# A change to a kernel

A Trainium2 kernel in Tile. Each change is traced through the code before it is run; then its result is given, and at the end why.

## The inputs

From the reference program:

~~~python
kernel_name = 'mk_flamingo_gated_d2_seqx_r4_493b93'
~~~

The reference program's inputs, by name, type and shape:

~~~text
x: float32 [4, 512, 512]
ctx_2048: float32 [4, 512, 512]
g_xattn: float32 [2]
g_ffn: float32 [2]
L0_xattn_wq: float32 [512, 512]
L0_xattn_bq: float32 [512]
L0_xattn_wkv: float32 [1024, 512]
L0_xattn_bkv: float32 [1024]
L0_xattn_wp: float32 [512, 512]
L0_xattn_bp: float32 [512]
L0_ffn_gate_w: float32 [512, 8]
L0_ffn_w1: float32 [8, 512, 448]
L0_ffn_w2: float32 [8, 448, 512]
L0_ffn_w3: float32 [8, 512, 448]
L0_ffn_sw1: float32 [512, 448]
L0_ffn_sw2: float32 [448, 512]
L0_ffn_sw3: float32 [512, 448]
L0_ffn_expert_bias: float32 [8]
L1_xattn_ln_w: float32 [512]
L1_xattn_ln_b: float32 [512]
L1_xattn_wq: float32 [2048, 512]
L1_xattn_wq_scale: float32 []
L1_xattn_q_in_scale: float32 [512]
L1_xattn_wqx: float32 [2048, 512]
L1_xattn_wqx_scale: float32 []
L1_xattn_qx_in_scale: float32 [512]
L1_xattn_wk: float32 [1024, 512]
L1_xattn_wk_scale: float32 []
L1_xattn_k_in_scale: float32 [512]
L1_xattn_wv: float32 [1024, 512]
L1_xattn_wv_scale: float32 []
L1_xattn_v_in_scale: float32 [512]
L1_xattn_w_kv_x: float32 [2048, 512]
L1_xattn_qln_w: float32 [128]
L1_xattn_qln_b: float32 [128]
L1_xattn_kln_w: float32 [128]
L1_xattn_kln_b: float32 [128]
L1_xattn_qxln_w: float32 [128]
L1_xattn_qxln_b: float32 [128]
L1_xattn_kxln_w: float32 [128]
L1_xattn_kxln_b: float32 [128]
L1_xattn_wproj: float32 [512, 4096]
L1_xattn_proj_w_scale: float32 []
L1_xattn_proj_in_scale: float32 []
L1_xattn_proj_smooth: float32 [4096]
L1_ffn_w_gate_up: float32 [2816, 512]
L1_ffn_w_down: float32 [512, 1408]
L1_ffn_norm_weight: float32 [512]
~~~

## The kernel

This version passes the check below. Parts that the changes do not touch are left out, as marked.

~~~python
import math
from contextlib import ExitStack
from functools import partial
import concourse.bass as bass
import concourse.tile as tile
from concourse import mybir
from concourse.bass import ts
from concourse.masks import make_identity
from concourse._compat import with_exitstack
F32 = mybir.dt.float32
BF = mybir.dt.bfloat16
F32R = mybir.dt.float32r
# ... lines 13 to 18 left out
PSUM = bass.MemoryType.PSUM
P = 128
B, S, D = 4, 512, 512
T = B * S
NT = T // P
TB = S // P
KC = D // P
# ... lines 26 to 28 left out
H0, DH0 = 16, 32
E, HID, HC = 8, 448, 112
NHC = HID // HC
SLOTS = (2 * T + E * (P - 1)) // P
# ... lines 33 to 35 left out
HP = 2 * HPG
F, FCH = 1408, 256
NF = F // P
_COLS = [
    ("bq", 4), ("bk", 4), ("ln_w", 4), ("ln_b", 4),
# ... lines 41 to 44 left out
_ROWS = [
# ... lines 46 to 49 left out
    out, at = {}, 0
# ... lines 51 to 55 left out
ROWS, NROWS = _offsets(_ROWS)
class Kernel:
    def __init__(self, ctx, tc, a, out):
        self.tc, self.nc, self.a, self.out = tc, tc.nc, a, out
        self.flip = 0
        nc = self.nc
        const = ctx.enter_context(tc.tile_pool(name="const", bufs=1))
        self.const = const
        self.small = ctx.enter_context(tc.tile_pool(name="small", bufs=4))
        self.x = const.tile([P, NT, D], F32, name="x_res")
        self.pcol = const.tile([P, NCOLS], F32, name="pcol_sb")
        self.rows = const.tile([P, NROWS], F32, name="rows_sb")
        nc.sync.dma_start(self.pcol, a["pcol"])
        nc.sync.dma_start(self.rows, a["rows"].partition_broadcast(P))
        self.ident = const.tile([P, P], F32, name="ident")
        make_identity(nc, self.ident)
        self.identb = const.tile([P, P], BF, name="identb")
        nc.vector.tensor_copy(self.identb, self.ident)
        self.ones = const.tile([P, P], F32, name="ones")
        nc.gpsimd.memset(self.ones, 1.0)
        self.neghalf = const.tile([P, 8], F32, name="neghalf")
        nc.gpsimd.memset(self.neghalf, -0.5)
        self.tg = const.tile([P, 4], F32, name="tg")
        nc.scalar.activation(self.tg, self.row("gates"), AF.Tanh)
    def col(self, name):
        lo, hi = COLS[name]
        return self.pcol[:, lo:hi]
    def row(self, name):
        lo, hi = ROWS[name]
        return self.rows[:, lo:hi]
    def evac(self, out, in_):
        self.flip ^= 1
        if self.flip:
            self.nc.vector.tensor_copy(out, in_)
        else:
            self.nc.scalar.copy(out, in_)
# ... lines 92 to 96 left out
    def layernorm(self, pairs):
        nc, n = self.nc, len(pairs)
        mv = self.small.tile([P, n, 2], F32, tag="ln_mv")
        for i, (_, src) in enumerate(pairs):
# ... lines 101 to 105 left out
        for i, (dst, src) in enumerate(pairs):
            nc.vector.tensor_scalar(
                dst, src, mv[:, i, 0:1], rstd[:, i : i + 1], ALU.subtract, ALU.mult
# ... lines 109 to 114 left out
        self.nc.vector.tensor_reduce(out, src, AX.X, ALU.max, apply_absolute_value=True)
# ... lines 116 to 124 left out
class Codes:
    def __init__(self, k, pool):
        nc = k.nc
        self.k, self.pool = k, pool
        lo, hi = COLS["q_in"][0], COLS["smooth"][1]
        self.rin = pool.tile([P, hi - lo], F32, name="r_in")
        nc.vector.reciprocal(self.rin, k.pcol[:, lo:hi])
    def place(self, i, dtype, name):
        return self.pool.tile([P, KC, S], dtype, tag=f"g_xq{i}", name=name)
class Ordered:
    def __init__(self, tc, engine):
        self.tc, self.engine = tc, engine
# ... lines 137 to 139 left out
class Beat:
    PLACES = (
        "begin", "gate", "weighed", "divide", "evacuate", "normal", "turned", "squares", "gated",
        "scores", "weigh", "project", "turn_in", "turn", "rest", "codes", "load",
    )
    def __init__(self):
        self.steps, self.loads = {}, {}
    def at(self, tick, place, step, busy=None):
        if busy is not None:
            self.loads[tick, busy] = self.loads.get((tick, busy), 0) + 1
        self.steps.setdefault(tick, {}).setdefault(self.PLACES.index(place), []).append(step)
    def load(self, tick, engine):
        return self.loads.get((tick, engine), 0)
    def run(self):
        for tick in range(min(self.steps), max(self.steps) + 1):
            while tick in self.steps and self.steps[tick]:
                place = min(self.steps[tick])
                for step in self.steps[tick].pop(place):
                    step()
def xattn_int8(k):
    nc, tc, a = k.nc, k.tc, k.a
    VE, AE, GE, PE, SY = (
        Ordered(tc, e) for e in (nc.vector, nc.scalar, nc.gpsimd, nc.tensor, nc.sync)
    )
    HG = KC
    UNIT = 16
    with ExitStack() as ctx:
        wpool = ctx.enter_context(tc.tile_pool(name="a_w", bufs=1))
        p1 = ctx.enter_context(tc.tile_pool(name="a_1", bufs=1))
        p2 = ctx.enter_context(tc.tile_pool(name="a_2", bufs=2))
# ... lines 170 to 178 stand in the diff
        ps_o = ctx.enter_context(tc.tile_pool(name="a_pso", bufs=1, space=PSUM))
        scale = 1.0 / math.sqrt(DH0)
        beat = Beat()
        at = beat.at
        behind = {VE: 0.0, AE: 0.0}
        def work(engine, us):
            behind[engine] += us
        def evac(out, in_, us):
            if behind[VE] < behind[AE]:
                work(VE, us)
                VE.tensor_copy(out, in_)
            else:
                work(AE, us)
                AE.copy(out, in_)
        wkvT = wpool.tile([P, KC, 2 * D], F32, name="wkvT")
        wkv = a["wkvT"].rearrange("(c p) o -> p c o", p=P)
        xs = a["x"].rearrange("(n p) d -> p n d", p=P)
        ctxTs = {}
        def load_x(b):
            SY.dma_start(k.x[:, ts(b, TB), :], xs[:, ts(b, TB), :])
        def load_ctx(b, chunks=((0, KC),)):
            ctxTs[b] = p2.tile([P, KC, S], F32, tag="a_ctxT", name=f"a_ctxT{b}")
            of = a["ctxT"][:, ts(b, S)].rearrange("(c p) t -> p c t", p=P)
            for c0, c1 in chunks:
                SY.dma_start(ctxTs[b][:, c0:c1], of[:, c0:c1])
                if b == 0:
                    SY.dma_start(wkvT[:, c0:c1, 0:D], wkv[:, c0:c1, 0:D])
        def spread(name):
            v = wpool.tile([P, D], F32, name=f"{name}_sb")
            SY.dma_start(v, a[name].partition_broadcast(P))
# ... lines 209 to 211 left out
        k.slots = tc.dram_tile([SLOTS * P, D], F32, name="slots_in")
        def clear_slot(n):
            SY.dma_start(k.slots[ts(n, P)], zero)
        def transposed(pool_tag, src, ic, name):
            pt = ps_m.tile([P, S], BF, tag="ps_m", name=name)
            for t in range(TB):
                PE.transpose(pt[:, ts(t, P)], src[:, t, ts(ic, P)], k.identb)
            return pt
        class Coded:
            def __init__(self, name):
                self.name = name
                self.s = wpool.tile([P, KC], F32, name=f"s_{name}")
                self.wT = wpool.tile([P, KC, D], BF, name=f"T_{name}")
            def load(self):
                self.ws = []
                for oc in range(KC):
                    w = p6.tile([P, D], F32, tag="a_tmp", name=f"raw_{self.name}{oc}")
                    SY.dma_start(w, a[self.name][ts(oc, P), :])
                    self.ws.append(w)
            def largest(self, oc):
                if oc == 0:
                    self.am = k.small.tile([P, KC], F32, tag="w_am", name="w_am")
                VE.tensor_reduce(
                    self.am[:, oc : oc + 1], self.ws[oc], AX.X, ALU.max,
                    apply_absolute_value=True,
                )
                work(VE, 0.7)
            def scales(self, codes):
# ... lines 240 to 242 left out
                self.codes = codes()
            def code(self, oc):
                GE.tensor_scalar(
                    self.ws[oc], self.ws[oc], self.r[:, oc : oc + 1], MAGIC, ALU.mult, ALU.add
                )
                GE.tensor_scalar(
                    self.codes[:, oc, :], self.ws[oc], -MAGIC, 1.0, ALU.add, ALU.mult
                )
            def turn(self, ic):
                self.pt = transposed("w", self.codes, ic, f"ptw_{self.name}{ic}")
            def turned(self, ic):
                evac(self.wT[:, ic, :], self.pt, 0.6)
        wq, wp = Coded("wq"), Coded("wp")
        bq = wpool.tile([P, KC], F32, name="bq_scaled")
        sp_row = wpool.tile([P, D], F32, name="sp_row")
        rowed = {}
        def scale_query():
            VE.tensor_scalar(wq.s, wq.s, scale, None, ALU.mult)
            VE.tensor_scalar(bq, k.col("bq"), scale, None, ALU.mult)
        def rows_of(cols):
            rowed["pb"] = pb = ps_m.tile([P, S], F32, tag="ps_m", name="rows")
            for t in range(TB):
                diag = k.small.tile([P, P], F32, tag="diag", name="diag")
                GE.tensor_scalar(diag, k.ident, cols[:, t : t + 1], 1.0, ALU.mult, ALU.mult)
                PE.matmul(pb[:, ts(t, P)], lhsT=k.ones, rhs=diag, start=True, stop=True)
        def codes8_place():
            return p2.tile([P, 2, KC, D], BF, tag="a_q4", name="codes_wq")[:, 0]
        def x_codes_place():
            return p1.tile([P, TB, D], BF, tag="a_xc", name="a_xc")
        class Batch:
            def __init__(self, b):
                self.b, self.oT = b, {}
            def begin(self):
                b = self.b
                self.ctxT = ctxTs.pop(b)
                self.v = p2.tile([P, TB, D], F32, tag="a_v", name=f"a_v{b}")
            def multiply_value(self, t, ic):
                if ic == 0:
                    self.pv = ps_m.tile([P, D], F32, tag="ps_m", name="pv")
                PE.matmul(
                    self.pv, lhsT=self.ctxT[:, ic, ts(t, P)], rhs=wkvT[:, ic, D : 2 * D],
                    start=(ic == 0), stop=(ic == KC - 1),
                )
            def value(self, t):
                VE.tensor_tensor(self.v[:, t, :], self.pv, bv, ALU.add)
                work(VE, 0.7)
            def stats(self, t):
# ... lines 290 to 303 left out
                work(VE, 1.0)
            def norm(self, t):
                mv, rstd = self.st.pop(t)
                self.xn[t] = xn = p6.tile([P, D], F32, tag="a_tmp", name=f"a_xn{self.b}_{t}")
                VE.tensor_scalar(
                    xn, k.x[:, self.b * TB + t, :], mv[:, 0:1], rstd, ALU.subtract, ALU.mult
# ... lines 310 to 313 left out
                work(VE, 1.4)
            def code(self, t):
                if t == 0:
                    self.xc = x_codes_place()
                one = slice(t, t + 1)
                xn = self.xn.pop(t)
                VE.tensor_scalar(
                    self.sx[:, one], self.am[:, one], 1.0 / 127.0, 1e-8, ALU.mult, ALU.max
                )
                VE.reciprocal(self.rx[:, one], self.sx[:, one])
                VE.tensor_scalar(xn, xn, self.rx[:, one], MAGIC, ALU.mult, ALU.add)
                VE.tensor_scalar(self.xc[:, t, :], xn, -MAGIC, None, ALU.add)
                work(VE, 1.3)
            def turn(self, ic):
                if ic == 0:
                    self.xcT = p1.tile([P, KC, S], BF, tag="a_xcT", name=f"a_xcT{self.b}")
                self.pt = transposed("x", self.xc, ic, "pt_xc")
            def turned(self, ic):
                evac(self.xcT[:, ic, :], self.pt, 0.6)
            def rows(self):
                rows_of(self.sx)
# ... lines 335 to 362 stand in the diff
                PE.matmul(
                    self.pk, lhsT=wkvT[:, ic, ts(self.oc, P)], rhs=self.batch.ctxT[:, ic, :],
# ... lines 365 to 375 stand in the diff
                    PE.matmul(
                        self.pq, lhsT=wq.wT[:, ic, ts(self.oc, P)],
                        rhs=self.batch.xcT[:, ic, :], start=(ic == 0), stop=(ic == KC - 1),
                    )
            def scale_query(self):
                self.qs = p6.tile([P, S], F32, tag="a_tmp", name="qs")
                VE.scalar_tensor_tensor(
                    self.qs, self.pq, wq.s[:, self.oc : self.oc + 1], self.batch.sx_row,
                    ALU.mult, ALU.mult,
# ... lines 385 to 402 stand in the diff
            def scores(h, qt):
                got = {}
# ... lines 405 to 411 stand in the diff
                    VE.tensor_reduce(nm, pss, AX.X, ALU.max, negate=True)
                    got["p"] = p4.tile([P, S], F32, tag="a_p", name="p")
                    n = oc * 4 + h
                    AE.activation(
                        got["p"], pss, AF.Exp, bias=nm,
# ... lines 417 to 423 stand in the diff
                            [P, TB, 2 * P], F32, tag="a_pT", name=f"a_pT{heads.name}_{h}_{qt}"
                        )
                    got["pt"] = pt = ps_t.tile([P, TB, P], F32, tag="ps_t", name="pt")
                    for c in range(TB):
                        PE.transpose(pt[:, c, :], got["p"][:, ts(c, P)], k.ident)
                def evacuate():
                    evac(pTs[h, qt // 2][:, :, ts(qt % 2, P)], got["pt"], 0.65)
                return score, turn, evacuate
            def begin():
                if oc == 0:
                    batch.sums = p2.tile([P, TB, H0], F32, tag="a_sums", name=f"a_sums{batch.b}")
                batch.oT[oc] = p5.tile([P, S], F32, tag="a_oT", name=f"a_oT{heads.name}")
            def weigh(half):
                got = {}
                def part(c):
                    if c == 0:
                        got["po"] = ps_o.tile([P, 2 * P], F32, tag="ps_o", name="po")
                    for c in (c, c + 1):
                        for h in range(4):
                            PE.matmul(
                                got["po"][ts(h, DH0)],
                                lhsT=batch.v[:, c, ts(oc * 4 + h, DH0)],
                                rhs=pTs[h, half][:, c, :], start=(c == 0), stop=(c == TB - 1),
                            )
                def evacuate():
                    evac(batch.oT[oc][:, ts(half, 2 * P)], got["po"], 0.4)
                return part, evacuate
            at(u, "begin", begin)
            for half in range(2):
                for h in range(4):
                    for q in range(2):
                        n = u + half * 8 + 2 * h + q
                        score, turn, evacuate = scores(h, half * 2 + q)
                        at(n, "scores", score)
                        at(n + 2, "turn", turn)
                        at(n + 3, "evacuate", evacuate)
                part, evacuate = weigh(half)
                n = u + half * 8 + 7
                at(n + 4, "weigh", partial(part, 0))
                at(n + 5, "weigh", partial(part, 2))
                at(n + 6, "normal", evacuate)
        def project(m, batch, qt):
            got = {}
            xt = k.x[:, batch.b * TB + qt, :]
            def turn_in():
                got["pt"] = pt = ps_m.tile([P, D], F32, tag="ps_m", name="pt_o")
                for c in range(KC):
                    PE.transpose(pt[:, ts(c, P)], batch.oT[c][:, ts(qt, P)], k.ident)
                got["rs"] = rs = k.small.tile([P, H0], F32, tag="a_rs", name="a_rs")
                VE.reciprocal(rs, batch.sums[:, qt, :])
            def divide():
                got["o"] = o = p6.tile([P, D], F32, tag="a_tmp", name="o")
                VE.tensor_tensor(
                    o.rearrange("p (h d) -> p h d", d=DH0),
                    got["pt"].rearrange("p (h d) -> p h d", d=DH0),
                    got["rs"][:, :, None].to_broadcast([P, H0, DH0]),
# ... lines 480 to 483 left out
                work(VE, 1.5)
            def code():
# ... lines 486 to 490 left out
                got["c8"] = c8 = p2.tile([P, D], BF, tag="a_oc", name="a_oc")
                VE.tensor_scalar(o, o, ro, MAGIC, ALU.mult, ALU.add)
                VE.tensor_scalar(c8, o, -MAGIC, None, ALU.add)
                work(VE, 1.3)
            def turn():
                got["pt"] = pt = ps_m.tile([P, D], BF, tag="ps_m", name="pt_c8")
                for c in range(KC):
                    PE.transpose(pt[:, ts(c, P)], got["c8"][:, ts(c, P)], k.identb)
            def turned():
                got["c8T"] = p2.tile([P, D], BF, tag="a_ocT", name="a_ocT")
                evac(got["c8T"], got["pt"], 0.6)
            def multiply():
                got["pp"] = pp = ps_m.tile([P, D], F32, tag="ps_m", name="pp")
                for c in range(KC):
                    PE.matmul(
                        pp, lhsT=got["c8T"][:, ts(c, P)], rhs=wp.wT[:, c, :],
                        start=(c == 0), stop=(c == KC - 1),
                    )
            def scaled():
                got["y"] = y = p6.tile([P, D], F32, tag="a_tmp", name="y")
                VE.scalar_tensor_tensor(y, got["pp"], got["so"], sp_row, ALU.mult, ALU.mult)
                GE.tensor_tensor(y, y, bp, ALU.add)
                work(VE, 0.7)
            def add():
                VE.scalar_tensor_tensor(xt, got["y"], k.tg[:, 0:1], xt, ALU.mult, ALU.add)
                work(VE, 0.7)
            at(m, "turn_in", turn_in)
            at(m + 1, "normal", divide)
# ... lines 519 to 527 stand in the diff
        wq.load()
        load_ctx(0, [(c, c + 1) for c in range(KC)])
        bv = spread("bv")
        SY.dma_start(wkvT[:, :, D : 2 * D], wkv[:, :, D : 2 * D])
        first.begin()
        groups = [Heads(batch, oc) for batch in batches for oc in range(HG)]
        for t in range(TB):
            first.stats(t)
        for oc in range(KC):
            wq.largest(oc)
        wq.scales(codes8_place)
        for oc in range(KC):
            wq.code(oc)
        scale_query()
# ... lines 542 to 577 stand in the diff
                g = b * HG + oc
# ... lines 579 to 618 stand in the diff
def moe(k, split, codes8, scratch, ffn):
    nc, tc, a = k.nc, k.tc, k.a
    with ExitStack() as ctx:
        p1 = ctx.enter_context(tc.tile_pool(name="m_1", bufs=1))
        p2 = ctx.enter_context(tc.tile_pool(name="m_2", bufs=2))
        p4 = ctx.enter_context(tc.tile_pool(name="m_4", bufs=4))
        p6 = ctx.enter_context(tc.tile_pool(name="m_6", bufs=7))
        ps = ctx.enter_context(tc.tile_pool(name="m_s", bufs=2))
        ps_m = ctx.enter_context(tc.tile_pool(name="m_psm", bufs=2, space=PSUM))
        ps_h = ctx.enter_context(tc.tile_pool(name="m_psh", bufs=4, space=PSUM))
        ps_o = ctx.enter_context(tc.tile_pool(name="m_pso", bufs=2, space=PSUM))
        rows_in = k.slots
        rows_out = tc.dram_tile([SLOTS * P, D], F32, name="slots_out")
        w13 = [
            p1.tile([P, KC, 2, HID], F32, tag=f"m_w13_{j}", name=f"m_w13_{j}") for j in range(2)
        ]
        w2 = [p1.tile([HC, NHC, D], F32, name=f"m_w2_{j}") for j in range(2)]
        def load_shared():
            nc.sync.dma_start(w13[1], a["sw13"])
            nc.sync.dma_start(w2[1], a["sw2"])
        gw = p1.tile([P, KC, E], F32, name="gate_w")
# ... lines 640 to 650 left out
        before = p1.tile([P, P], F32, name="before")
# ... lines 652 to 665 left out
        for b in range(B):
            k.layernorm([(xn[b][:, t, :], k.x[:, b * TB + t, :]) for t in range(TB)])
            for c in range(KC):
                pt = ps_m.tile([P, S], F32, tag="ps_m")
                for t in range(TB):
                    nc.tensor.transpose(pt[:, ts(t, P)], xn[b][:, t, ts(c, P)], k.ident)
                k.evac(xT[b][:, c, :], pt)
            pg = ps_m.tile([P, TB, E], F32, tag="ps_m")
# ... lines 674 to 679 left out
            k.evac(lg[:, ts(b, TB), :], pg)
        silus = []
        def shared(b):
            h = p6.tile([HC, NHC, S], F32, tag="m_big", name=f"m_h{b}")
            for m in range(NHC):
                pu = ps_h.tile([HC, S], F32, tag="ps_h")
                pw = ps_h.tile([HC, S], F32, tag="ps_h")
                for half, pp in enumerate((pu, pw)):
                    for c in range(KC):
                        nc.tensor.matmul(
                            pp, lhsT=w13[1][:, c, half, ts(m, HC)], rhs=xT[b][:, c, :],
# ... lines 691 to 703 left out
        def bc(col):
            return col[:, :, None].to_broadcast([P, NT, E])
# ... lines 706 to 712 left out
        nc.vector.tensor_tensor(sc, lg, bc(mx), ALU.subtract)
# ... lines 714 to 724 left out
        for r in range(2):
# ... lines 726 to 730 left out
            first = by_token(f"r_first{r}")
            nc.vector.tensor_reduce(first, at, AX.X, ALU.min)
            hot = by_expert(f"r_hot{r}")
            nc.vector.tensor_tensor(hot, at, bc(first), ALU.is_equal)
# ... lines 735 to 739 left out
        pt = ps_m.tile([P, 2, NT, E], F32, tag="ps_m", name="r_counts")
# ... lines 741 to 743 left out
        src = 0
# ... lines 745 to 758 left out
        src = 0
# ... lines 760 to 778 left out
        for r, hot in enumerate(hots):
# ... lines 780 to 790 left out
        def at_rows(of, r, n):
            return bass.IndirectOffsetOnAxis(ap=where[r][:, n : n + 1], axis=0)
        scatters = []
        for n in range(NT):
            for r in range(2):
# ... lines 796 to 802 left out
                tc.declare_no_dep(scatters[-1], group="scatter", reason="rows are distinct")
# ... lines 804 to 807 left out
        def load(s):
            e = got["e", s] = nc.values_load(
                owners[:, s : s + 1], engines=(mybir.EngineType.SP,), min_val=0, max_val=E - 1,
                skip_runtime_bounds_check_because="it is at most E - 1 by construction",
            )
            got["new", s] = None if s < 2 else e != got["e", s - 2]
            nc.sync.dma_start(w13[s % 2], a["w13"][e], cond=got["new", s])
        def load_rows(s):
            work = p6.tile([P, 4, D], F32, tag="m_big", name=f"m_work{s}")
            rows = nc.scalar.dma_start(work[:, 0, :], rows_in[ts(s, P), :])
            for scatter in scatters:
                tc.add_manual_dep(
                    rows.ins, scatter.name,
# ... lines 821 to 823 left out
            tc.add_manual_dep(
                rows.ins, silus[B * NHC - NHC - 1].name,
# ... lines 826 to 828 left out
                reason="order of ScalarE's queue",
            )
            got["work", s] = work
        def load_down(s):
            nc.sync.dma_start(w2[s % 2], a["w2"][got["e", s]], cond=got["new", s])
        def turn_in(s):
            work = got["work", s]
            pt = ps_m.tile([P, KC, P], F32, tag="ps_m")
            for c in range(KC):
                nc.tensor.transpose(pt[:, c, :], work[:, 0, ts(c, P)], k.ident)
            k.evac(work[:, 1, :].rearrange("p (c t) -> p c t", c=KC), pt)
        def up(s):
            work, w = got["work", s], w13[s % 2]
            pu = ps_h.tile([P, HID], F32, tag="ps_h")
            pw = ps_h.tile([P, HID], F32, tag="ps_h")
            for c in range(KC):
                for half, pp in enumerate((pu, pw)):
                    nc.tensor.matmul(
                        pp, lhsT=work[:, 1, ts(c, P)], rhs=w[:, c, half, :],
                        start=(c == 0), stop=(c == KC - 1),
                    )
            nc.scalar.activation(work[:, 2, 0:HID], pu, AF.Silu)
            nc.vector.tensor_tensor(work[:, 2, 0:HID], work[:, 2, 0:HID], pw, ALU.mult)
        def turn_hidden(s):
            work = got["work", s]
            pt = ps_m.tile([P, NHC, P], F32, tag="ps_m")
            for m in range(NHC):
                nc.tensor.transpose(pt[:HC, m, :], work[:, 2, ts(m, HC)], k.ident)
            k.evac(work[:HC, 3, :].rearrange("p (c t) -> p c t", c=NHC), pt[:HC])
        def down(s):
            work, w = got.pop(("work", s)), w2[s % 2]
            po = ps_o.tile([P, D], F32, tag="ps_o")
            for m in range(NHC):
                nc.tensor.matmul(
                    po, lhsT=work[:HC, 3, ts(m, P)], rhs=w[:, m, :],
# ... lines 864 to 867 left out
            nc.scalar.dma_start(rows_out[ts(s, P), :], y)
# ... lines 869 to 880 left out
        for s in range(2):
            load(s)
            load_down(s)
        turn_in(0)
        up(0)
        turn_in(1)
        for s in range(SLOTS):
# ... lines 888 to 890 left out
            if s + 2 < SLOTS:
                load(s + 2)
                turn_in(s + 2)
# ... lines 894 to 909 left out
        for j, name in enumerate(("kxln_w", "kxln_b")):
            nc.vector.tensor_scalar(
                kaff[:, j : j + 1], k.col(name), 1.0 / math.sqrt(D1), None, ALU.mult
            )
        VE, AE, GE, PE = (Ordered(tc, e) for e in (nc.vector, nc.scalar, nc.gpsimd, nc.tensor))
        beat = Beat()
        at = beat.at
# ... lines 917 to 919 left out
        def fetch(m, n):
            ys = []
            def gather():
                for r in range(2):
                    y = p4.tile([P, D], F32, tag="m_row", name=f"m_got{n}_{r}")
                    tc.keep_in_program_order(
                        nc.gpsimd.indirect_dma_start(y, None, rows_out, at_rows(where, r, n))
# ... lines 927 to 934 left out
            at(m, "codes", gather)
            at(m + 2, "codes", add)
# ... lines 937 to 942 left out
        def context(n, i, b, t):
# ... lines 944 to 946 left out
            def multiply():
                got["pk"] = pk = ps_h.tile([P, 2 * 2, D1], F32, tag="ps_h", name="m_pk")
                for c in range(KC):
                    PE.matmul(
                        pk, lhsT=ctxT[b][:, c, ts(t, P)], rhs=ws[i][:, c, :],
                        start=(c == 0), stop=(c == KC - 1),
                    )
            def squares():
                junk = ps.tile([P, D1], F32, tag="s_raw")
                ss = k.small.tile([P, 2], F32, tag="g_ss")
                for h in range(2):
                    AE.activation(
                        junk, got["pk"][:, h, :], AF.Square, accum_out=ss[:, h : h + 1]
                    )
                AE.activation(ss, ss, AF.Identity, scale=1.0 / D1, bias=eps)
                got["rstd"] = k.small.tile([P, 2], F32, tag="g_rstd", name="m_rstd")
                GE.tensor_tensor(got["rstd"], ss, k.neghalf[:, :2], ALU.pow)
                AE.copy(kv[:, 1], got["pk"][:, 2:4, :])
            def norm():
                VE.tensor_tensor(
                    hn, got["pk"][:, 0:2, :],
                    got["rstd"][:, :, None].to_broadcast([P, 2, D1]), ALU.mult,
                )
            def turn():
# ... lines 971 to 977 left out
            at(n, "project", multiply)
            at(n + 1, "squares", squares)
            at(n + 2, "normal", norm)
            at(n + 2, "turn", turn)
            at(n + 3, "normal", evacuate)
            at(n + 3, "load", lambda: nc.sync.dma_start(scratch["kx"][b, i, t], kv))
        units = [(i, b, t) for i in range(NP) for b in range(B) for t in range(TB)]
        for n, unit in enumerate(units):
            context(n, *unit)
        for b in range(1, B):
            at(b - 1, "load", partial(load_context, b))
        for i in range(1, NP):
            at(16 * i - 11, "load", partial(load_weights, i))
            for c in range(KC):
                at(16 * i - 6 + c, "rest", partial(centre, i, c))
        first = [codes8.place(i, F32R, f"g_xq{i}_0") for i in range(4)]
# ... lines 994 to 1004 left out
        def norm(t, part):
# ... lines 1006 to 1008 left out
            if part:
                mv, rstd = got["st", t]
                src = k.x[:, t, :] if part == 1 else xn
                VE.tensor_scalar(xn, src, mv[:, 0:1], rstd, ALU.subtract, ALU.mult)
            if part < 2:
                got["st", t] = stats(xn if part else k.x[:, t, :])
        def turn(c):
# ... lines 1016 to 1018 left out
        def affine(c):
            got["ln"] = lnT = ps.tile([P, S], F32, tag="s_hl", name="m_ln")
            VE.tensor_scalar(
                lnT, got["pt"], k.col("ln_w")[:, c : c + 1], k.col("ln_b")[:, c : c + 1],
                ALU.mult, ALU.add,
            )
        def code(c, i):
            j = i * KC + c
            y = p2.tile([P, S], BF, tag="f_y")
            VE.tensor_scalar(y, got["ln"], codes8.rin[:, j : j + 1], FP8_MAX, ALU.mult, ALU.min)
            VE.tensor_scalar(y, y, -FP8_MAX, None, ALU.max)
            e = p2.tile([P, S], U16, tag="f_e")
            c2 = p2.tile([P, S], BF, tag="f_c")
# ... lines 1032 to 1035 left out
            GE.tensor_tensor(first[i][:, c, :], t, c2, ALU.subtract)
        for n in range(TB):
            fetch(2 + 2 * n, n)
            for part in range(3):
                at(5 + 3 * n + part, "codes", partial(norm, n, part))
        for n in range(TB, NT):
            fetch(19 + 3 * (n - TB), n)
        for c in range(KC):
            m = 20 + 9 * c
            at(m, "turn_in", partial(turn, c))
            at(m + 1, "normal", partial(affine, c))
            for i in range(4):
                at(m + 1 + 2 * i, "codes", partial(code, c, i))
        beat.run()
        return first
def centred(k, w, heads):
    nc = k.nc
    wv = w.rearrange("p (h d) -> p h d", d=D1)
    m = k.small.tile([P, heads], F32, tag="s_mean")
    nc.vector.tensor_reduce(m, wv, AX.X, ALU.add)
    nc.vector.tensor_scalar(m, m, -1.0 / D1, None, ALU.mult)
    nc.vector.tensor_tensor(wv, wv, m[:, :, None].to_broadcast([P, heads, D1]), ALU.add)
def split_weights(k):
# ... lines 1059 to 1066 left out
    def scaled(out, raw, name, c):
        nc.vector.tensor_scalar(out, raw, k.col(name)[:, c : c + 1], None, ALU.mult)
    def halves(pool, raw, to):
        hl = pool.tile([P, 2, 512], F32R, tag="s_hl")
        nc.scalar.copy(hl[:, 0, :], raw)
        nc.gpsimd.tensor_tensor(hl[:, 1, :], raw, hl[:, 0, :].bitcast(F32), ALU.subtract)
        nc.sync.dma_start(to, hl.bitcast(F32))
# ... lines 1074 to 1077 left out
    def query(name, i, c, pool):
        raw = fetch(pool, a[f"w_{name}"][i, :, c, :])
        scaled(raw, raw, f"{name}_in", c)
        centred(k, raw, HP)
        halves(pool, raw, s[name][i, :, c])
    def key_value(i, c, pool):
        raw = fetch(pool, a["w_kv"][i, :, c, :])
        scaled(raw[:, 0:256], raw[:, 0:256], "k_in", c)
        scaled(raw[:, 256:512], raw[:, 256:512], "v_in", c)
        centred(k, raw[:, 0:256], 2)
        halves(pool, raw, s["kv"][i, :, c])
    def project(i, src, h, pool):
        halves(pool, fetch(pool, a["w_proj"][i, src, h]), s["proj"][i, src, h])
    steps = []
    for i in range(NP):
        for name in ("q", "qx"):
            steps += [partial(query, name, i, c) for c in range(KC)]
        steps += [partial(key_value, i, c) for c in range(KC)]
        steps += [partial(project, i, src, h) for src in range(2) for h in range(HP)]
    return s, steps
def attend_and_feed(k, scratch, codes8, sources, ffn):
    nc, tc, a = k.nc, k.tc, k.a
    VE, AE, GE, PE = (Ordered(tc, e) for e in (nc.vector, nc.scalar, nc.gpsimd, nc.tensor))
    UNIT = HP * TB
    with ExitStack() as ctx:
        p1 = ctx.enter_context(tc.tile_pool(name="g_1", bufs=1))
        p2 = ctx.enter_context(tc.tile_pool(name="g_2", bufs=2))
        p3 = ctx.enter_context(tc.tile_pool(name="g_3", bufs=3))
        p4 = ctx.enter_context(tc.tile_pool(name="g_4", bufs=4))
        p6 = ctx.enter_context(tc.tile_pool(name="g_6", bufs=6))
        p13 = ctx.enter_context(tc.tile_pool(name="g_13", bufs=13))
        sm4 = ctx.enter_context(tc.tile_pool(name="g_sm", bufs=4))
        ps_p = ctx.enter_context(tc.tile_pool(name="g_psp", bufs=2, space=PSUM))
        ps_s = ctx.enter_context(tc.tile_pool(name="g_pss", bufs=2, space=PSUM))
        ps_t = ctx.enter_context(tc.tile_pool(name="g_pst", bufs=2, space=PSUM))
        ps_w = ctx.enter_context(tc.tile_pool(name="g_psw", bufs=1, space=PSUM))
        ps_o = ctx.enter_context(tc.tile_pool(name="g_pso", bufs=1, space=PSUM))
# ... lines 1115 to 1121 left out
        ):
# ... lines 1123 to 1126 left out
            nc.vector.tensor_scalar(
                aff[name][:, 0:1], k.col(f"{ln}_w"), k.row(ws), gain, ALU.mult, ALU.mult
            )
            nc.vector.tensor_scalar(aff[name][:, 1:2], k.col(f"{ln}_b"), gain, None, ALU.mult)
# ... lines 1131 to 1135 left out
        at = beat.at
        def coded(y, out):
            VE.tensor_scalar(y, y, -FP8_MAX, None, ALU.max)
            e = p2.tile([P, S], U16, tag="f_e")
            c = p2.tile([P, S], BF, tag="f_c")
            VE.tensor_scalar(e, y.bitcast(U16), 0x7F80, None, ALU.bitwise_and)
            VE.tensor_scalar(c, e.bitcast(BF), 2.0**-6, 1.5 * 2.0**20, ALU.max, ALU.mult)
            t = p2.tile([P, S], F32, tag="g_ct")
            GE.tensor_tensor(t, y, c, ALU.add)
            GE.tensor_tensor(out, t, c, ALU.subtract)
        def scaled(src, j):
            y = p2.tile([P, S], BF, tag="f_y")
            VE.tensor_scalar(y, src, rin[:, j : j + 1], FP8_MAX, ALU.mult, ALU.min)
            return y
        def load_w(of, got, key, parts):
            got[key] = []
            for n, part in enumerate(parts):
# ... lines 1153 to 1155 left out
                got[key].append(w)
        def project_in(u0, ticks, b, i, src, sources):
# ... lines 1158 to 1160 left out
            def begin():
                of["q"] = p2.tile([P, HP, S], F32, tag="g_qT", name=f"g_qT{tag}")
                of["k"] = p2.tile([P, 2, S], F32, tag="g_kT", name=f"g_kT{tag}")
            def begin_v():
                of["v"] = p2.tile([P, TB, 2 * D1], F32, tag="g_v", name=f"g_v{tag}")
            at(u0, "begin", begin)
            at(u0 + 5, "begin", begin_v)
            w = scratch[name][i]
            at(u0 + ticks["load_q"], "load", partial(
                load_w, f"q{tag}", of, "wq",
                [w[:, c, half] for c in range(KC) for half in range(2)],
            ))
            def normalise(ps, heads, kind, got):
                junk = p2.tile([P, D1], F32, tag="g_sq")
                ss = sm4.tile([P, heads], F32, tag=f"g_ss{heads}")
                for h in range(heads):
                    AE.activation(junk, ps[:, h, :], AF.Square, accum_out=ss[:, h : h + 1])
                AE.activation(ss, ss, AF.Identity, scale=ws2[kind], bias=eps)
                got["rstd"] = sm4.tile([P, heads], F32, tag=f"g_rstd{heads}", name=f"g_rstd{heads}")
                GE.tensor_tensor(got["rstd"], ss, k.neghalf[:, :heads], ALU.pow)
            def product(m, t, heads, kind):
                got = {}
                def multiply():
                    got["ps"] = pq = ps_p.tile([P, heads, D1], F32, tag="ps_p", name="ps_p")
                    if heads == HP:
                        x = sources[1 if src else 0]
                        parts = [(c, of["wq"][2 * c + half]) for c in range(KC) for half in range(2)]
                    else:
                        x = sources[2]
                        parts = [(c, of["wk"][c][:, half]) for c in range(KC) for half in range(2)]
# ... lines 1191 to 1201 left out
                def turn():
# ... lines 1203 to 1205 left out
                def evacuate():
                    w, bias = aff[kind][:, 0:1], aff[kind][:, 1:2]
# ... lines 1208 to 1239 left out
            else:
# ... lines 1241 to 1246 left out
                def value(m, t):
                    got = {}
                    def multiply():
                        got["ps"] = pv = ps_p.tile([P, 2, D1], F32, tag="ps_p", name="ps_p")
                        for c in range(KC):
                            for half in range(2):
                                PE.matmul(
                                    pv, lhsT=sources[3][:, c, ts(t, P)],
                                    rhs=of["wv"][c][:, half],
                                    start=(c == 0 and half == 0),
                                    stop=(c == KC - 1 and half == 1),
                                )
                    def evacuate():
                        vt = of["v"][:, t, :].rearrange("p (h d) -> p h d", d=D1)
                        AE.activation(vt, got["ps"], AF.Copy, scale=k.row("wv_s"))
                    at(m, "project", multiply)
                    at(m + 1, "squares", evacuate)
# ... lines 1264 to 1267 left out
        def attend(u0, ticks_out, b, i, src, of):
            codes, pTs, wp = {}, {}, []
            def load():
                for h in range(HP):
                    w = p4.tile([P, 2, 512], F32R, tag="g_wp", name=f"g_wp{b}_{i}_{src}_{h}")
                    nc.sync.dma_start(w.bitcast(F32), scratch["proj"][i, src, h])
                    wp.append(w)
            at(u0 + UNIT, "load", load)
            def scores(n, h, qt):
                got = {}
                def score():
                    pss = ps_s.tile([P, S], F32, tag="ps_s")
                    PE.matmul(
                        pss, lhsT=of["q"][:, h, ts(qt, P)], rhs=of["k"][:, h // HPG, :],
# ... lines 1282 to 1292 left out
                def turn():
                    if qt % 2 == 0:
                        pTs[h, qt // 2] = p3.tile(
# ... lines 1296 to 1310 left out
            def weigh(n, h):
# ... lines 1312 to 1325 left out
                def first():
                    got["y"] = scaled(got["po"], j)
                def rest():
                    codes[h] = p6.tile([P, S], F32R, tag="g_cq", name=f"g_cq{b}_{i}_{src}{h}")
# ... lines 1330 to 1332 left out
            def project_out(m, t):
                got = {}
                def multiply():
# ... lines 1336 to 1355 left out
        def tokens(u0, b):
# ... lines 1357 to 1374 left out
            def turn(c):
# ... lines 1376 to 1384 left out
            def code(c, i):
# ... lines 1386 to 1406 left out
        def feed(t0, b, t, box):
# ... lines 1408 to 1414 left out
            def enter():
                got["sm"] = sm4.tile([P, 24], F32, tag="t_sm", name=f"t_sm{n}")
                if last:
                    got["work"] = codes8.pool.tile(
# ... lines 1419 to 1422 left out
                else:
                    if t == 0:
                        box["work"] = p1.tile([P, 2048], F32, tag="g_xn", name=f"t_work{b}")
                    got["work"], got["xn"] = box["work"], ffn.xt
                    src = ffn.xt if t else k.x[:, 0, :]
                work = got["work"]
# ... lines 1429 to 1433 left out
            def col(j, m=1):
                return got["sm"][:, j : j + m]
# ... lines 1436 to 1440 left out
            def normal():
# ... lines 1442 to 1469 left out
            def turn_in():
# ... lines 1471 to 1501 left out
            def largest():
# ... lines 1503 to 1555 left out
        of = project_in(0, by_src[0], *units[0], sources)
        xq = sources
        for n, (b, i, src) in enumerate(units):
# ... lines 1559 to 1567 left out
            after = units[n + 2][2] if n + 2 < len(units) else 1
# ... lines 1569 to 1577 left out
class Ffn:
    def __init__(self, k):
        tc, const = k.tc, k.const
        self.k = k
        self.mid = tc.dram_tile([NT, P, D], F32, name="x_mid")
        self.codes = tc.dram_tile([P, KC * 2 * F + NF * D], F8, name="ffn_codes")
        self.inv_g = const.tile([P, 1], F32, name="inv_g")
        self.inv_dg = const.tile([P, 1], F32, name="inv_dg")
        flat = k.x.rearrange("p n d -> p (n d)")
        lo = TB * D
        hi = lo + (KC * 2 * F + NF * D) // 4
        self.w8 = flat[:, lo:hi].bitcast(F8)
        self.wg = self.w8[:, 0 : KC * 2 * F].rearrange("p (c o) -> p c o", c=KC)
        self.wd = self.w8[:, KC * 2 * F :].rearrange("p (f d) -> p f d", f=NF)
        self.norm_w = flat[:, hi : hi + D]
        self.xt = flat[:, hi + D : hi + 2 * D]
        self.hc = flat[:, hi + 2 * D : hi + 2 * D + F // 2].bitcast(BF)
# ... lines 1595 to 1602 left out
    def weights(self, codes8, psum):
        k, nc, a = self.k, self.k.nc, self.k.a
        of = []
# ... lines 1606 to 1608 left out
        turn, got = [0], {}
# ... lines 1610 to 1637 left out
        def code(name, src, lo):
# ... lines 1639 to 1656 left out
def kernel_body(ctx: ExitStack, tc: tile.TileContext, a: dict, out: bass.AP):
# ... lines 1658 to 1660 left out
    with tc.tile_pool(name="codes", bufs=1) as pool:
        codes8 = Codes(k, pool)
        ffn = Ffn(k)
        first = moe(k, split, codes8, scratch, ffn)
        attend_and_feed(k, scratch, codes8, first, ffn)
def _arrays(inputs):
# ... lines 1667 to 1689 left out
    rows = np.concatenate([row[name].reshape(-1) for name, _ in _ROWS])
# ... lines 1691 to 1733 left out
~~~

## The check

Each version is built for the chip and then run in the instruction-level simulator with its race detector on. The run must end, and the outputs must be finite and agree with the reference within bounds. A version can fail by a data race, a semaphore race, a deadlock, NaN or inf, wrong values, a read of memory that it has not written, or a refusal by the build. The simulator fills memory that was never written with NaN and refuses most reads of bytes that still belong to an earlier tile. Tile gives a tile its slot at its first write; tiles of one tag take their slots in the order in which the code first writes them, while other ready work may be reordered; a deadlock over slots is found when the kernel is built. The race detector takes semaphore waits and drains, with what follows from them, as order. Queue order serves between TensorE's matmuls and transposes, except in the row-tile case below; on another engine it does not order a compute instruction's write after an earlier compute instruction's read, whatever the distance. It also counts as data races, when nothing orders them, two engines on one PSUM bank and 32-partition quadrant, reads included; two matmuls from different row tiles of one tiling mode into one bank and quadrant; and two Pool instructions in which different Q7 cores both read or both write the same 16 partitions, the cores being counted from each operand's start partition. A wait on an engine's compute instruction covers its earlier compute instructions. Most reads of SBUF or PSUM bytes last written under another tensor's name are refused, padding included.

## Change 1, to the kernel above

~~~diff
--- before.py
+++ after.py
@@ -170,9 +170,6 @@
         p4 = ctx.enter_context(tc.tile_pool(name="a_4", bufs=4))
         p5 = ctx.enter_context(tc.tile_pool(name="a_5", bufs=5))
         p6 = ctx.enter_context(tc.tile_pool(name="a_6", bufs=6))
-        dram = ctx.enter_context(
-            tc.tile_pool(name="a_d", bufs=2, space=bass.MemoryType.DRAM)
-        )
         ps_m = ctx.enter_context(tc.tile_pool(name="a_psm", bufs=2, space=PSUM))
         ps_s = ctx.enter_context(tc.tile_pool(name="a_pss", bufs=3, space=PSUM))
         ps_t = ctx.enter_context(tc.tile_pool(name="a_pst", bufs=2, space=PSUM))
@@ -335,28 +332,36 @@
             def rows_out(self):
                 self.sx_row = p1.tile([P, S], F32, tag="a_sxrow", name=f"a_sxrow{self.b}")
                 evac(self.sx_row, rowed["pb"], 0.65)
-        def stacked(name, src, bias):
-            hl = p2.tile([P, 2, S], F32R, tag="a_hl", name=f"hl_{name}")
-            AE.activation(hl[:, 0, :], src, AF.Identity, bias=bias)
-            VE.scalar_tensor_tensor(
-                hl[:, 1, :], src, bias, hl[:, 0, :].bitcast(F32), ALU.add, ALU.subtract
-            )
-            work(AE, 0.6)
-            work(VE, 0.7)
-            by_half = dram.tile([P, 2, S], F32, tag="a_dhl", name=f"dhl_{name}")
-            SY.dma_start(by_half, hl.bitcast(F32))
-            return by_half
-        def stack(name, by_half, order):
-            made = p2.tile([P, 4, S], F32R, tag=f"a_{name[0]}4", name=f"st_{name}")
-            for r, half in enumerate(order):
-                SY.dma_start(
-                    made[ts(r, DH0)].bitcast(F32),
-                    by_half[:, half, :].rearrange("(h p) s -> p h s", p=DH0),
-                )
-            return made
+        class Stack:
+            def __init__(self, name, order):
+                self.name, self.order = name, order
+            def high(self, src, bias):
+                self.src, self.bias = src, bias
+                self.hl = hl = p2.tile([P, 2, S], F32R, tag="a_hl", name=f"hl_{self.name}")
+                AE.activation(hl[:, 0, :], src, AF.Identity, bias=bias)
+                work(AE, 0.7)
+            def low(self):
+                hl = self.hl
+                VE.scalar_tensor_tensor(
+                    hl[:, 1, :], self.src, self.bias, hl[:, 0, :].bitcast(F32),
+                    ALU.add, ALU.subtract,
+                )
+                work(VE, 0.75)
+            def send(self):
+                self.made = made = p2.tile(
+                    [P, 4, S], F32R, tag=f"a_{self.name[0]}4", name=f"st_{self.name}"
+                )
+                for r, half in enumerate(self.order):
+                    for h in range(4):
+                        SY.dma_start(
+                            made[ts(r, DH0), h, :].bitcast(F32),
+                            self.hl[ts(h, DH0), half, :].bitcast(F32),
+                        )
         class Heads:
             def __init__(self, batch, oc):
                 self.batch, self.oc, self.name = batch, oc, f"{batch.b}_{oc}"
+                self.k = Stack(f"k{self.name}", (0, 1, 0, 1))
+                self.q = Stack(f"q{self.name}", (0, 0, 1, 1))
             def multiply_key(self, ic):
                 if ic == 0:
                     self.pk = ps_m.tile([P, S], F32, tag="ps_m", name="pk")
@@ -365,11 +370,7 @@
                     start=(ic == 0), stop=(ic == KC - 1),
                 )
             def key(self):
-                self.dk = stacked(
-                    f"k{self.name}", self.pk, k.col("bk")[:, self.oc : self.oc + 1]
-                )
-            def stack_key(self):
-                self.k = stack(f"k{self.name}", self.dk, (0, 1, 0, 1))
+                self.k.high(self.pk, k.col("bk")[:, self.oc : self.oc + 1])
             def multiply_query(self):
                 self.pq = ps_m.tile([P, S], F32, tag="ps_m", name="pq")
                 for ic in range(KC):
@@ -385,18 +386,18 @@
                 )
                 work(VE, 0.7)
             def query(self):
-                self.dq = stacked(f"q{self.name}", self.qs, bq[:, self.oc : self.oc + 1])
-            def stack_query(self):
-                self.q = stack(f"q{self.name}", self.dq, (0, 0, 1, 1))
-            def plan(self, u, query):
-                for ic in range(KC):
-                    at(u + 1 + ic, "project", partial(self.multiply_key, ic))
-                at(u + 5, "squares", self.key)
-                at(u + 6, "load", self.stack_key)
-                at(u + query, "project", self.multiply_query)
-                at(u + query + 1, "normal", self.scale_query)
-                at(u + query + 2, "squares", self.query)
-                at(u + query + 3, "load", self.stack_query)
+                self.q.high(self.qs, bq[:, self.oc : self.oc + 1])
+            def plan(self, u):
+                at(u + 2, "project", self.multiply_query)
+                at(u + 3, "normal", self.scale_query)
+                at(u + 4, "squares", self.query)
+                at(u + 5, "normal", self.q.low)
+                at(u + 5, "load", self.q.send)
+                for ic, n in enumerate((0, 1, 5, 6)):
+                    at(u + n, "project", partial(self.multiply_key, ic))
+                at(u + 7, "squares", self.key)
+                at(u + 8, "normal", self.k.low)
+                at(u + 8, "load", self.k.send)
         def attend(u, heads):
             batch, oc = heads.batch, heads.oc
             pTs = {}
@@ -405,7 +406,7 @@
                 def score():
                     pss = ps_s.tile([P, S], F32, tag="ps_s", name="pss")
                     PE.matmul(
-                        pss, lhsT=heads.q[:, h, ts(qt, P)], rhs=heads.k[:, h, :],
+                        pss, lhsT=heads.q.made[:, h, ts(qt, P)], rhs=heads.k.made[:, h, :],
                         start=True, stop=True,
                     )
                     nm = k.small.tile([P, 1], F32, tag="nm", name="nm")
@@ -417,7 +418,7 @@
                         accum_out=batch.sums[:, qt, n : n + 1],
                     )
                     work(VE, 0.7)
-                    work(AE, 0.8)
+                    work(AE, 0.9)
                 def turn():
                     if qt % 2 == 0:
                         pTs[h, qt // 2] = p5.tile(
@@ -519,9 +520,9 @@
             at(m + 2, "codes", code)
             at(m + 3, "turn_in", turn)
             at(m + 4, "turned", turned)
-            at(m + 4, "project", multiply)
-            at(m + 5, "normal", scaled)
-            at(m + 6, "codes", add)
+            at(m + 5, "project", multiply)
+            at(m + 6, "normal", scaled)
+            at(m + 7, "codes", add)
         batches = [Batch(b) for b in range(B)]
         first = batches[0]
         load_x(0)
@@ -542,36 +543,31 @@
         def code_tokens(t):
             first.norm(t)
             first.code(t)
-        def make_value(t):
-            for ic in range(KC):
-                first.multiply_value(t, ic)
-        code_tokens(0)
-        code_tokens(1)
+        for t in range(TB):
+            code_tokens(t)
         for ic in range(KC):
             groups[0].multiply_key(ic)
         groups[0].key()
-        groups[0].stack_key()
-        make_value(0)
-        code_tokens(2)
-        first.value(0)
-        code_tokens(3)
+        groups[0].k.low()
+        groups[0].k.send()
         for ic in range(KC):
             wq.turn(ic)
             wq.turned(ic)
-        make_value(1)
         for ic in range(KC):
             first.turn(ic)
             first.turned(ic)
-        first.value(1)
         first.rows()
         first.rows_out()
         groups[0].multiply_query()
         groups[0].scale_query()
         groups[0].query()
-        groups[0].stack_query()
-        for t in (2, 3):
-            make_value(t)
+        groups[0].q.low()
+        groups[0].q.send()
+        for t in range(3):
+            for ic in range(KC):
+                first.multiply_value(t, ic)
             first.value(t)
+        wp.load()
         bp = spread("bp")
         for b, batch in enumerate(batches):
             for oc in range(HG):
@@ -579,40 +575,42 @@
                 u = g * UNIT
                 attend(u, groups[g])
                 if g + 1 < len(groups):
-                    groups[g + 1].plan(u, 8 if oc == 0 else 6)
+                    groups[g + 1].plan(u)
             u = b * HG * UNIT
-            for t, m in enumerate((0, 2, 7, 9)):
+            for t, m in enumerate((0, 1, 8, 9)):
                 project(u + HG * UNIT + m, batch, t)
             if b + 1 < B:
                 after = batches[b + 1]
                 at(u + 1, "load", partial(load_ctx, b + 1))
-                at(u + 9, "begin", after.begin)
+                at(u + 7, "begin", after.begin)
                 for t in range(TB):
-                    n = u + t * UNIT + 10
-                    for ic in range(KC):
-                        at(n + ic, "project", partial(after.multiply_value, t, ic))
-                    at(n + KC, "normal", partial(after.value, t))
-                    n = u + 29 + 5 * t
+                    n = u + t * UNIT
+                    for ic, m in enumerate((8, 9, 13, 14)):
+                        at(n + m, "project", partial(after.multiply_value, t, ic))
+                    at(n + 15, "normal", partial(after.value, t))
+                    n = u + 18 + 4 * t
                     at(n, "codes", partial(after.stats, t))
                     at(n + 1, "codes", partial(after.norm, t))
                     at(n + 2, "codes", partial(after.code, t))
                 for ic in range(KC):
-                    n = u + 3 * UNIT + 1 + ic
+                    n = u + 2 * UNIT + 5 + 2 * ic
                     at(n, "turn_in", partial(after.turn, ic))
                     at(n + 1, "turned", partial(after.turned, ic))
-                at(u + 3 * UNIT + 5, "turn_in", after.rows)
-                at(u + 3 * UNIT + 6, "turned", after.rows_out)
+                at(u + 2 * UNIT + 13, "turn_in", after.rows)
+                at(u + 2 * UNIT + 14, "turned", after.rows_out)
+        for ic in range(KC):
+            at(0, "project", partial(first.multiply_value, 3, ic))
+        at(1, "normal", partial(first.value, 3))
         for b in range(1, B):
             at(5 + 16 * (b - 1), "load", partial(load_x, b))
-        at(8, "load", wp.load)
         for oc in range(KC):
-            at(13 + oc, "codes", partial(wp.largest, oc))
-            at(18 + oc, "codes", partial(wp.code, oc))
-            at(24 + oc, "turn_in", partial(wp.turn, oc))
-            at(25 + oc, "turned", partial(wp.turned, oc))
-        at(17, "codes", partial(wp.scales, x_codes_place))
-        at(28, "turn_in", lambda: rows_of(wp.s))
-        at(29, "turned", lambda: evac(sp_row, rowed["pb"], 0.65))
+            at(1 + oc, "codes", partial(wp.largest, oc))
+            at(6 + oc, "codes", partial(wp.code, oc))
+            at(10 + oc, "turn_in", partial(wp.turn, oc))
+            at(11 + oc, "turned", partial(wp.turned, oc))
+        at(5, "codes", partial(wp.scales, x_codes_place))
+        at(15, "turn_in", lambda: rows_of(wp.s))
+        at(16, "turned", lambda: evac(sp_row, rowed["pb"], 0.65))
         for n in range(SLOTS):
             at(40 + 5 * n, "load", partial(clear_slot, n))
         beat.run()
~~~

### Trace

1. Hunks in order.
 - The DRAM pool `a_d` goes.
 - `stacked`/`stack` become class `Stack` (`high`, `low`, `send`), touching tags `a_hl`, `a_k4`, `a_q4` (2 slots each). `Heads` makes two `Stack` objects.
 - `key`, `query` and `plan` are retimed; `score` reads `heads.q.made` and `heads.k.made`.
 - One `work` figure changes. `project` moves `multiply`, `scaled` and `add` one tick later.
 - The prologue is reordered, `wp.load()` moves into it, and value block 3 of batch 0 moves into ticks 0 and 1.
 - The beat table is retimed, touching `ps_m` (2 banks), `a_tmp` (6), `a_xc`, `a_xcT`, `a_sxrow` (1 each), `a_v`, `a_ctxT`, `a_oT`.

2. Data through `Stack.send`. For r, h it copies `hl[ts(h, DH0), half, :]` into `made[ts(r, DH0), h, :]`. With r=0, h=0, partitions 0..31 go to 0..31; with r=2, h=1, source 32..63 goes to 64..95; the last pair is source 96..127 to 96..127. Both sides are [32, 512] F32, with partitions in dim 0 only, which is what the Trainium skill's DMA page demands of an SBUF side. The old path gave `made[32r+p, h, s] = hl[32h+p, half, s]`, the same. Sixteen copies cover all 128 partitions and all four h, so `score` reads nothing unwritten. The orders (0,1,0,1) and (0,0,1,1) are kept.

3. Is the direct SBUF-to-SBUF copy ordered after both halves? `high` writes half 0 on ScalarE, `low` writes half 1 on VectorE and reads half 0. The DMA reads tile `hl`, so Tile's tracking yields waits on both. In code, `low` is at u+5 "normal" and `send` at u+5 "load"; for keys both are at u+8. "load" is last in `PLACES`. The skill's DMA page says a DMA reading another's output needs its semaphore; no DMA now reads a DMA's result inside the chain.

4. Operands. `low` for keys takes `self.src` = `pk` in PSUM plus `hl` in SBUF: one PSUM tensor. For queries both are SBUF starting at partition 0. ScalarE and VectorE both read bank `pk`, but `low` waits for `high` through `hl[:, 0, :]`, so no bank conflict.

5. Slots of `a_hl`, `a_q4`, `a_k4`. Order of `a_hl`: k0, q0, q1 (tick 4), k1 (7), q2 (20). q1 takes k0's slot, sent in the prologue. `a_q4`: `codes_wq` (2·4·512·2 = 8192 bytes), q0 (4·512·4 = 8192), q1 at tick 5, for which `codes_wq` must be free; `wq.turn` is in the prologue. q2 at tick 21 needs q0, last scored at tick 15. k2 at 24 needs k0, likewise done at 15. Middle and late groups repeat with period 16.

6. Could `ps_m` need a third bank while PE still owes a matmul to an open one? PE is issued through `Ordered`, so that could be a deadlock. Group 0 of a batch b ≥ 1, ticks relative to u:
 - 0: `pk`, then `pt_o` of t0. 1: `divide` (normal) frees it before `turn_in` of t1.
 - 2: `divide` frees t1, `pq` taken. 3: `scale_query` frees `pq`, then `pt_c8` t0.
 - 4: `turned` frees, t1's `pt_c8`. 5: `turned` frees, `pp` t0. 6: `scaled` frees, `pp` t1. 7: freed.
 - 8: `k.low` (normal) is the last reader of `pk`; `pv` follows at "project", then `pt_o` t2.
 - 9: swap to t3. 10: free. 11: `pt_c8` t2. 12: swap. 13: `turned` frees, `pp` t2. 14: swap. 15: `scaled` and `value` free everything.
 The peak is two.

7. Other groups. Group 2: `pk` 0 to 8, `pq` 2 to 3, `pt_xc` 5→6, 7→8, 9→10, 11→12, rows 13→14, `pv` 8→15. At tick 8 "normal" and "turned" precede "project". Peak two.
 Group 0 of batch 0: tick 0 opens `pk` (plan registered first), then `pv` for block 3; tick 1 "normal" frees `pv`; tick 2 takes `pq`. The `wp` turns run 10→11 to 13→14 beside `pv`; rows at tick 15 come after `value` at "normal" and end at 16 "turned", before the next `pk` at 16 "project". Peak two. Last batch: no `after`, fewer tiles; after tick 256 there is no `pk` or `pv`.

8. Accumulation split over ticks 0, 1, 5, 6 and 8, 9, 13, 14: does another group clear its bits? `pk` and `pv` each fill a 2 KiB bank, and other groups sit in other tiles. The start flag's clear stays within one bank, so partial sums hold.

9. `a_tmp` with `wp.load()` early. In the prologue come four raw wq tiles, xn0..3, qs0, then four raw wp. xn2 is the seventh and reuses xn0, freed by `code(0)` just before. The wp loads need tiles whose last readers (`wq.code` on GE, `code`, `q.low` on VE) precede them in code. During the beat wp holds four until `wp.code(3)` at tick 9; qs1 lives 3 to 5: five of six. Later `xn` at 19 to 20 and qs at 19 to 21 are few. In group 0 of b ≥ 1, `o`, `y` and qs overlap at three or so.

10. wp chain: `largest` 1..4, `scales` 5, `code` 6..9 ("codes"), `turn` 10 reads all four code rows. The single `a_xc` slot: batch 0's codes are released by `first.turn` in the prologue; batch 1's first write is tick 20, after `wp.turn` at 13. `wp.wT` is first read at 69, `sp_row` at 70.

11. Next batch's tokens: `load_x(1)` tick 5, `stats` 18, 22, 26, 30, `code` 20..32, `turn` 37. `a_xcT` is overwritten from 38; its last old reader is group 3's query at 34. `sx_row` is written at 46, last old read at 35, next read at 51. Stats lines are left out, but `sx` is made and read in this same sequence.

12. `ctxT`: `load_ctx(b+1)` at u+1, `begin` at u+7, `multiply_value` from u+8, group 4(b+1) keys from u+48: `self.ctxT` exists. The evicted context last served keys at u−64+38. `a_v` for b+1 is first written at u+15; the slot's old reader, `weigh`, ends at u+4. Batch 0's block 3 is written at tick 1; the first `weigh` is tick 11.

13. Does `project` at U+8 and U+9 read finished data? `oT[3]` half 1 is evacuated at U−16+8+7+6 = U+5; half 0 at U−3, before U+0 and U+1. The fifth `a_oT` slot is taken at U+13, the next at U+29, after U+9. `a_oc` holds two at most (2→3, 3→4); `a_ocT` 4→5 and 5→6 holds two.

14. Names: `Heads.k` is reached as `self.k`, while `k.col` remains the closure's. No printed use of `dk`, `dq`, `stack_key` or `dram` remains. `made` is set at run time before tick u+16, and for group 0 in the prologue.

15. Weighing: the riskiest new access is the DMA read of `hl` into `made`, closed by the tile dependencies on `low` and `high` and by the 2-slot counts. The tight `ps_m` schedule never exceeds two open banks. Some small-pool lines are unseen. The forecast is a pass.

Verdict before the run: it passes the check (chance of passing: 88 in 100).

### Result

The version passed the check.

## Why change 1 passed

A near version deadlocked:

~~~text
DeadlockException: Deadlock detected!
Tile pq_394 (needed by I-395, InstMatmult from kernel.py::139) is waiting for a slot of tag 'ps_m' of pool 'a_psm' (bufs=2); all of that tag's slots are held by pk_372, pv_374.
If the tiles on a line above must be live at the same time, raise bufs= for their tag or give some of them another tag.
  line 1730, in kernel: with tile.TileContext(nc) as tc:
~~~

From that version to this one:

~~~diff
--- before.py
+++ after.py
@@ -564,5 +564,5 @@
         groups[0].q.low()
         groups[0].q.send()
-        for t in range(2):
+        for t in range(3):
             for ic in range(KC):
                 first.multiply_value(t, ic)
@@ -578,5 +578,5 @@
                     groups[g + 1].plan(u)
             u = b * HG * UNIT
-            for t, m in enumerate((-1, 1, 8, 10)):
+            for t, m in enumerate((0, 1, 8, 9)):
                 project(u + HG * UNIT + m, batch, t)
             if b + 1 < B:
@@ -599,9 +599,7 @@
                 at(u + 2 * UNIT + 13, "turn_in", after.rows)
                 at(u + 2 * UNIT + 14, "turned", after.rows_out)
-        for t in (2, 3):
-            for ic in range(KC):
-                n = 4 * (t - 2) + ic
-                at(n, "project", partial(first.multiply_value, t, ic))
-            at(4 * (t - 1), "normal", partial(first.value, t))
+        for ic in range(KC):
+            at(0, "project", partial(first.multiply_value, 3, ic))
+        at(1, "normal", partial(first.value, 3))
         for b in range(1, B):
             at(5 + 16 * (b - 1), "load", partial(load_x, b))
~~~

The tightest place is `ps_m` with `bufs=2`. Group 1's plan opens `pk` at tick 0, and `k.low` last reads it at tick 8. `pq` needs the other slot at tick 2, because `plan` puts `multiply_query` at `u + 2`. TensorE work goes through `Ordered`, so an accumulator still open at tick 2 leaves its later matmuls behind `pq`.

The near version shows this. Its loop put block 2's matmuls at ticks 0 to 3 and `first.value` at tick 4. The message names `pq_394` waiting while `pk_372` and `pv_374` hold both slots. The missing matmuls of `pv` and `pk` are queued after `pq`, so neither slot can be released.

Here `for t in range(3)` finishes block 2 in the prologue. Block 3 has all four matmuls at tick 0, and `at(1, "normal", partial(first.value, 3))` frees its bank before tick 2. The rule is the code's program order plus the slot count that the message states.

Later ticks hold two banks at most. At u+8, `k.low` stands at "normal", ahead of the `pv` at "project". `project` holds no bank while `pk` and `pq` are both open: at u+2 the second `divide` at "normal" comes before `pq` at "project", and at u+3 `scale_query` at "normal" comes before `pt_c8` at "turn_in". The near version's other difference, `(-1, 1, 8, 10)`, is not named by its message.

On a chip. No chip run of this version is shown, and a pass in the simulator leaves that open.

The trace in hindsight. Step 7 decided it: "tick 1 "normal" frees `pv`; tick 2 takes `pq`", which is exactly what the near version lacked. Steps 6 and 7 recount correctly at a peak of two.

Step 9 is false in "overlap at three or so": `o` lives 1→2 and 2→3, `qs` 3→5, `y` 6→7 and 7→8, so two at most. Its "reuses xn0" is a guess: the raw wq tiles, last used by `wq.code` earlier in the code, may supply that slot.

Step 1's "One `work` figure changes" holds only for `score`: the figures that `stacked` had, 0.6 and 0.7, also become 0.7 and 0.75 in `Stack`. Step 7 did not walk the prologue's `ps_m` tiles, which come one or two at a time. Step 11 rested on left-out stats lines. The pass settles these and the small-pool doubt as far as the check goes, the slots already when the kernel was built.

To carry over. When matmuls of an accumulation are spread over ticks of an ordered TensorE queue, list every open tile of the PSUM tag at each tick, and check that each new one finds a slot whose holder needs no later matmul and has its last reader earlier in the code.
